# A change to a kernel

A Trainium2 kernel in raw Bass. Each change is traced through the code before it is run; then its result is given, and at the end why.

## The inputs

From the reference program:

~~~python
kernel_name = 'mk_adj_resnorm_d2_adj_r2_fb0e44'
_drawn_inputs = setup_inputs
def setup_inputs(seed: int=0):
    np.random.seed(seed)
    _w = jnp.asarray
    def _rec_inputs():
        import jax
        import jax.numpy as jnp
        _gk = jax.random.key(seed)
        x = -0.0002928 + 1 * jax.random.normal(jax.random.fold_in(_gk, 1), (32, 256, 256), jnp.float32)
        _w = (1.0 + jnp.arange(256, dtype=jnp.float32)) ** (-0.5)
        _w = _w / _w.mean()
        _pij = jnp.clip(0.015625 * _w[:, None] * _w[None, :], 0.0, 1.0)
        _a = jax.random.uniform(jax.random.fold_in(_gk, 2), (32, 256, 256)) < _pij
        _a = jnp.logical_or(_a, jnp.swapaxes(_a, -1, -2))
        _a = jnp.logical_or(_a, jnp.eye(256, dtype=bool))
        _af = _a.astype(jnp.float32)
        _af = _af * jax.random.uniform(jax.random.fold_in(_gk, 3), (32, 256, 256), jnp.float32, 0.05, 1)
        adj = _af
        return (x, adj)
    x, adj = _rec_inputs()
    def _L0_gnn_setup():
        import jax, jax.numpy as jnp
        import numpy as np
        B, N, DIN, DOUT, K = (4, 1024, 256, 256, 3)
        key = jax.random.key(seed)
        ks = jax.random.split(key, 8)
        X = jax.random.normal(ks[0], (B, N, DIN), dtype=jnp.float32)
        A = jax.random.uniform(ks[1], (B, N, N), dtype=jnp.float32)
        Wv = jax.random.normal(ks[2], (DIN, DOUT), dtype=jnp.float32) * 0.02
        bv = jax.random.normal(ks[3], (DOUT,), dtype=jnp.float32) * 0.02
        aw = jax.random.normal(ks[4], (2 * DOUT, 1), dtype=jnp.float32) * 0.05
        ab = jax.random.normal(ks[5], (1,), dtype=jnp.float32) * 0.05
        Wk = jax.random.normal(ks[6], (K, DIN, DOUT), dtype=jnp.float32) * 0.02
        bk = jax.random.normal(ks[7], (K, DOUT), dtype=jnp.float32) * 0.02
        return {'X': X, 'A': A, 'Wv': Wv, 'bv': bv, 'aw': aw, 'ab': ab, 'Wk': Wk, 'bk': bk}
    _L0_gnn_all = _L0_gnn_setup()
    _L0_gnn_in = {k: v for k, v in _L0_gnn_all.items() if k in ('Wv', 'bv', 'aw', 'ab', 'Wk', 'bk')}
    del _L0_gnn_all
    def _L1_gnn_setup():
        import jax, jax.numpy as jnp
        import numpy as np
        EPS = 1e-06
        key = jax.random.key(seed)
        k1, k2, k3 = jax.random.split(key, 3)
        B, N, F, O = (8, 2048, 256, 256)
        x = jax.random.normal(k1, (B, N, F), dtype=jnp.float32)
        adj = jax.random.uniform(k2, (B, N, N), dtype=jnp.float32)
        W = jax.random.normal(k3, (O, 2 * F), dtype=jnp.float32) * (1.0 / np.sqrt(2 * F))
        return {'x': x, 'adj': adj, 'W': W}
    _L1_gnn_all = _L1_gnn_setup()
    _L1_gnn_in = {k: v for k, v in _L1_gnn_all.items() if k in ('W',)}
    del _L1_gnn_all
    return {'x': x, 'adj': adj, 'L0_gnn_Wv': _L0_gnn_in['Wv'], 'L0_gnn_bv': _L0_gnn_in['bv'], 'L0_gnn_aw': _L0_gnn_in['aw'], 'L0_gnn_ab': _L0_gnn_in['ab'], 'L0_gnn_Wk': _L0_gnn_in['Wk'], 'L0_gnn_bk': _L0_gnn_in['bk'], 'L1_gnn_W': _L1_gnn_in['W']}
def setup_inputs(seed=0):
    import zlib
    import numpy as np
    out = dict(_drawn_inputs(seed))
    spreads = {}
    factors = {'L0_gnn_Wv': 3.249, 'L0_gnn_bv': 8.0, 'L0_gnn_aw': 3.373}
    for name, (base, spread) in spreads.items():
        noise = np.random.default_rng([zlib.crc32(name.encode()), seed]).standard_normal(out[name].shape)
        drawn = base * np.exp(spread * noise) if base else spread * noise
        out[name] = jnp.asarray(drawn.astype(out[name].dtype))
    for name, factor in factors.items():
        out[name] = (out[name] * factor).astype(out[name].dtype)
    return out
~~~

## The kernel

This version passes the check below. Parts that the changes do not touch are left out, as marked.

~~~python
import concourse.bass as bass
from concourse import mybir
from contextlib import ExitStack
def build(nc, x_in, adj_in, wv_in, bv_in, aw_in, ab_in, wk_in, bk_in, w1_in, out):
    f32, f32r = mybir.dt.float32, mybir.dt.float32r
    ALU, ACT, AX = mybir.AluOpType, mybir.ActivationFunctionType, mybir.AxisListType
    GRAPHS, N, D = x_in.shape
    P = 128
    NB = N // P
    DB = D // P
    LN_EPS, SUM_EPS, DEG_EPS, SLOPE = 1e-5, 1e-12, 1e-6, 0.2
    COLS = 4
    SJ, SI, SI_SLOPED = 0, 1, 2
    TILE = 32
    UNROLL = 4
    TILED = 2
    LAST = GRAPHS - 1
    FIRST_LOOPED = 2
    LOOPED = (GRAPHS - 2 - FIRST_LOOPED) // UNROLL * UNROLL
    AFTER = range(FIRST_LOOPED + LOOPED, LAST)
    CLOCK_TRANSPOSES = 8, 8, 4
    x_rows = x_in.rearrange("g (b p) d -> g p b d", p=P)
# ... lines 23 to 25 left out
    def here(base, c):
        return not isinstance(base, int) or 0 <= c < GRAPHS
    def done(base, c):
        return base + (c + 1)
# ... lines 30 to 35 left out
    def landed(base, c, transfers=1):
        return base * (8 * transfers) + 16 * transfers * (c // 2 + 1)
    ctx = ExitStack()
    with ctx:
        def sb(name, shape, dt=f32):
            return ctx.enter_context(nc.sbuf_tensor(name, shape, dt))
        def sem(name):
            return ctx.enter_context(nc.semaphore(name))
# ... lines 44 to 47 left out
        xt_hi, xt_lo = sb("xt_hi", [P, 2, DB, N], f32r), sb("xt_lo", [P, 2, DB, N], f32r)
# ... lines 49 to 57 left out
        y1 = sb("y1", [P, NB, D])
        x1 = sb("x1", [P, 2, NB, D])
        y2 = sb("y2", [P, NB, D])
        res = sb("res", [P, 2, NB, D])
# ... lines 62 to 66 left out
        mv1, mv2 = sb("mv1", [P, NB, 2]), sb("mv2", [P, NB, 2])
        ln_var, ln_rstd, ln_shift = (sb(f"ln_{name}", [P, 2, NB]) for name in ("var", "rstd", "shift"))
        w2_hi, w2_lo = sb("w2_hi", [P, DB, D + COLS], f32r), sb("w2_lo", [P, DB, D + COLS], f32r)
        w10_hi, w10_lo = sb("w10_hi", [P, DB, 2 * D], f32r), sb("w10_lo", [P, DB, 2 * D], f32r)
        wax_hi, wax_lo = sb("wax_hi", [P, DB, 2 * D], f32r), sb("wax_lo", [P, DB, 2 * D], f32r)
        wk = sb("wk", [P, 3, DB, D])
# ... lines 73 to 80 left out
        minus_half, minus_one, ln_eps = sb("minus_half", [P, NB]), sb("minus_one", [P, NB]), sb("ln_eps", [P, NB])
        ident = sb("ident", [P, P])
        def bank(name, shape):
            return ctx.enter_context(nc.psum_tensor(name, shape, f32))
        u_ps = bank("u_ps", [P, 2, 512])
        vh_ps = bank("vh_ps", [P, 2, 512])
        go_ps = bank("go_ps", [P, 2, 512])
        ta_ps = bank("ta_ps", [P, 2, 256])
        tb_ps = bank("tb_ps", [P, 2, 256])
        sj_ps = u_ps[:, :, 384:512]
        v_ps, h_ps = vh_ps[:, :, 0:D], vh_ps[:, :, D:2 * D]
        g_ps, o_ps = go_ps[:, :, 0:D], go_ps[:, :, D:2 * D]
        s_x = [sem(f"s_x{i}") for i in range(2)]
        s_xs = [sem(f"s_xs{i}") for i in range(2)]
        s_adj = [sem(f"s_adj{i}") for i in range(2)]
        s_res = [sem(f"s_res{i}") for i in range(2)]
        s_last = sem("s_last")
        s_wk = [sem(f"s_wk{i}") for i in range(3)]
        s_wcat, s_wv, s_const_in, s_bk = sem("s_wcat"), sem("s_wv"), sem("s_const_in"), sem("s_bk")
        s_ident0, s_ident, s_half = sem("s_ident0"), sem("s_ident"), sem("s_half")
        s_wt = sem("s_wt")
        a_w = sem("a_w")
        W2, W2_COLS, W1, W0, WX, WA = range(1, 7)
        g_w, v_w = sem("g_w"), sem("v_w")
# ... lines 105 to 108 left out
        a_xt, a_u, a_tt, a_bt = sem("a_xt"), sem("a_u"), sem("a_tt"), sem("a_bt")
        a_v, a_x1t, a_g, a_exp, a_deg = sem("a_v"), sem("a_x1t"), sem("a_g"), sem("a_exp"), sem("a_deg")
        p_xt, v_xt, xt_split = sem("p_xt"), sem("v_xt"), sem("xt_split")
        v_u, v_tt, v_bt = sem("v_u"), sem("v_tt"), sem("v_bt")
        v_v, v_x1t, v_g = sem("v_v"), sem("v_x1t"), sem("v_g")
        v_degc, v_deg = sem("v_degc"), sem("v_deg")
        v_alpha, v_sum, v_inv, v_exp = sem("v_alpha"), sem("v_sum"), sem("v_inv"), sem("v_exp")
        p_vh0 = sem("p_vh0")
        v_scores = sem("v_scores")
        v_hb, v_y1, v_mv1 = sem("v_hb"), sem("v_y1"), sem("v_mv1")
        v_y2, v_mv2 = sem("v_y2"), sem("v_mv2")
        g_t, g_badj, g_x1, g_res = sem("g_t"), sem("g_badj"), sem("g_x1"), sem("g_res")
        g_scales, v_x1, v_res = sem("g_scales"), sem("v_x1"), sem("v_res")
        block = ctx.enter_context(nc.Block())
        @block.sync
        def _(sp):
            def load_x(base, c):
                if here(base, c):
                    if here(base, c - 2):
                        sp.wait_ge(v_y1, done(base, c - 2))
                    sp.dma_start(x[:, c % 2], x_rows[base + c]).then_inc(s_x[c % 2], 16)
            def load_tiles(base, c):
                if here(base, c):
                    if here(base, c - 2 - TILED):
                        sp.wait_ge(v_xt, done_tiled(base, c - 2))
                    for t in range(P // TILE):
                        sp.dma_start(xs[t * TILE:(t + 1) * TILE, c % 2], x_tiles[base + c, t]).then_inc(s_xs[c % 2], 16)
            def load_adj(base, c):
                if not here(base, c):
                    return
                if here(base, c - 2):
                    sp.wait_ge(v_alpha, done(base, c - 2))
                    sp.wait_ge(g_badj, done(base, c - 2))
                sp.dma_start(adj[:, c % 2], adj_rows[base + c]).then_inc(s_adj[c % 2], 16)
            def store(base, c):
                if here(base, c):
                    sp.wait_ge(g_res, done(base, c))
                    sp.dma_start(out_rows[base + c], res[:, c % 2]).then_inc(s_res[c % 2], 16)
            def iteration(base, k):
                load_tiles(base, k + 2)
                load_adj(base, k + 2)
                load_x(base, k + 1)
                store(base, k - 2)
            def load_wk(i):
                sp.dma_start(wk[:, i], wk_in[i].rearrange("(b p) d -> p b d", p=P)).then_inc(s_wk[i], 16)
            load_x(0, 0)
            load_wk(2)
            load_x(0, 1)
            sp.dma_start(bv[:], bv_in.rearrange("(one d) -> one d", one=1).broadcast_to([P, D])).then_inc(s_const_in, 16)
            sp.dma_start(ab[:], ab_in.rearrange("(one d) -> one d", one=1).broadcast_to([P, 1])).then_inc(s_const_in, 16)
            load_wk(1)
            load_wk(0)
            load_adj(0, 0)
            load_tiles(0, 2)
            sp.dma_start(wcat[:], w1_in.rearrange("(b p) f -> p b f", p=P)).then_inc(s_wcat, 16)
            load_adj(0, 1)
            sp.dma_start(bk[:], bk_in.rearrange("(one k) d -> one k d", one=1).broadcast_to([P, 3, D])).then_inc(s_bk, 16)
            load_adj(0, 2)
            iteration(0, 1)
            with sp.Fori(0, LOOPED // UNROLL) as group:
                for k in range(FIRST_LOOPED, FIRST_LOOPED + UNROLL):
                    iteration(group * UNROLL, k)
            for k in AFTER:
                iteration(0, k)
            store(0, LAST - 2)
            store(0, LAST - 1)
            sp.wait_ge(g_res, done(0, LAST))
            sp.dma_start(out_rows[LAST, :, 0], res[:, LAST % 2, 0]).then_inc(s_last, 16)
            sp.wait_ge(s_res[(LAST - 1) % 2], landed(0, LAST - 1))
            sp.wait_ge(s_res[LAST % 2], landed(0, LAST - 2))
            sp.wait_ge(s_last, 16 * NB)
        @block.gpsimd
        def _(gp):
            nc.gpsimd.memset(ident[:], 0.0).then_inc(s_ident0, 1)
            nc.gpsimd.memset(minus_half[:], -0.5).then_inc(s_half, 1)
            nc.gpsimd.memset(minus_one[:], -1.0).then_inc(s_half, 1)
            nc.gpsimd.memset(ln_eps[:], LN_EPS).then_inc(s_half, 1)
            gp.wait_ge(s_ident0, 1)
            nc.gpsimd.affine_select(out=ident[:], in_=ident[:], compare_op=ALU.not_equal, fill=1.0, base=0,
                                    pattern=[[-1, P]], channel_multiplier=1).then_inc(s_ident, 1)
            gp.wait_ge(s_half, 3)
            def row_scales(layer, mv):
                nc.gpsimd.tensor_tensor(ln_var[:, layer], mv[:, :, 1], ln_eps[:], ALU.add)
                nc.gpsimd.tensor_tensor(ln_shift[:, layer], mv[:, :, 0], minus_one[:], ALU.mult)
                gp.drain()
                nc.gpsimd.tensor_tensor(ln_rstd[:, layer], ln_var[:, layer], minus_half[:], ALU.pow)
                gp.drain()
                return nc.gpsimd.tensor_tensor(ln_shift[:, layer], ln_shift[:, layer], ln_rstd[:, layer], ALU.mult)
            def normalise(layer, mv, src, dst, finished):
                row_scales(layer, mv)
                gp.drain()
                for b in range(NB):
                    last = nc.gpsimd.tensor_scalar(dst[:, b], src[:, b], ln_rstd[:, layer, b:b + 1], ln_shift[:, layer, b:b + 1],
                                                   ALU.mult, ALU.add)
                last.then_inc(finished, 1)
            def normalise_block0(nth, src, dst, finished):
                row_scales(0, mv1).then_inc(g_scales, 1)
                gp.wait_ge(g_scales, nth)
                nc.gpsimd.tensor_scalar(dst[:, 0], src[:, 0], ln_rstd[:, 0, 0:1], ln_shift[:, 0, 0:1],
                                        ALU.mult, ALU.add).then_inc(finished, 1)
            def split_xt(base, c):
                if here(base, c):
                    gp.wait_ge(a_xt, done(base, c))
                    nc.gpsimd.tensor_tensor(xt_lo[:, c % 2], xt[:], xt_hi[:, c % 2].bitcast(f32),
                                            ALU.subtract).then_inc(xt_split, 1)
            def scale_t(base, c):
                if here(base, c):
                    gp.wait_ge(v_inv, done(base, c))
                    nc.gpsimd.tensor_tensor(trans[:], trans[:], row_inv[:, :, None].broadcast_to([P, NB, N]),
                                            ALU.mult).then_inc(g_t, 1)
            def make_b(base, c):
                if here(base, c):
                    gp.wait_ge(v_deg, done(base, c))
                    if here(base, c - 1):
                        gp.wait_ge(p_bt, done(base, c - 1))
                    nc.gpsimd.tensor_tensor(badj[:], adj[:, c % 2],
                                            deg_inv[:, :, None].broadcast_to([P, NB, N]), ALU.mult).then_inc(g_badj, 1)
            def normalise_first(base, c):
                gp.wait_ge(v_mv1, done(base, c))
                normalise(0, mv1, y1[:], x1[:, c % 2], g_x1)
            def normalise_second(base, c):
                if here(base, c):
                    gp.wait_ge(v_mv2, done(base, c))
                    if here(base, c - 2):
                        gp.wait_ge(s_res[c % 2], landed(base, c - 2))
                    normalise(1, mv2, y2[:], res[:, c % 2], g_res)
            def iteration(base, k):
                make_b(base, k)
                normalise_second(base, k - 2)
                split_xt(base, k + 2)
                scale_t(base, k + 1)
                normalise_first(base, k)
            for nth, lo, hi, part in ((W2, w2_lo, w2_hi, 2), (W1, w10_lo[:, :, 0:D], w10_hi[:, :, 0:D], 1),
                                      (W0, w10_lo[:, :, D:2 * D], w10_hi[:, :, D:2 * D], 0)):
                gp.wait_ge(a_w, nth)
                nc.gpsimd.tensor_tensor(lo[:, :, 0:D], wk[:, part], hi[:, :, 0:D].bitcast(f32),
                                        ALU.subtract).then_inc(g_w, 1)
            make_b(0, 0)
            scale_t(0, 0)
            split_xt(0, 2)
            scale_t(0, 1)
            make_b(0, 1)
            normalise_first(0, 0)
            split_xt(0, 3)
            scale_t(0, 2)
# ... lines 254 to 256 left out
                    iteration(group * UNROLL, k)
            for k in AFTER:
                iteration(0, k)
            make_b(0, LAST)
            normalise_second(0, LAST - 2)
            gp.wait_ge(v_mv1, done(0, LAST))
            normalise_block0(1, y1[:], x1[:, LAST % 2], g_x1)
            normalise_second(0, LAST - 1)
            gp.wait_ge(v_mv1, done(0, LAST) + 1)
            gp.wait_ge(s_res[LAST % 2], landed(0, LAST - 2))
            normalise_block0(2, y1[:], res[:, LAST % 2], g_res)
        @block.scalar
        def _(act):
            def high(dst, src, finished):
                nc.scalar.activation(dst, src, ACT.Copy).then_inc(finished, 1)
            act.dma_start(wv[:], wv_in.rearrange("(b p) d -> p b d", p=P)).then_inc(s_wv, 16)
            act.dma_start(aw[:], aw_in.rearrange("(h d) one -> one h d", d=D).broadcast_to([P, 2, D])).then_inc(s_wv, 16)
            def exponentials(base, c):
                if not here(base, c):
                    return
                act.wait_ge(p_sj, done(base, c))
                for b in range(NB):
                    nc.scalar.activation(steep[:, b].rearrange("p (j q) -> p j q", q=P), sj_ps, ACT.Exp,
                                         bias=scores[:, b, SI:SI + 1])
                    last = nc.scalar.activation(gentle[:, b].rearrange("p (j q) -> p j q", q=P), sj_ps, ACT.Exp,
                                                bias=scores[:, b, SI_SLOPED:SI_SLOPED + 1], scale=SLOPE)
                last.then_inc(a_exp, 1)
            def degrees(base, c):
                if here(base, c):
                    act.wait_ge(s_adj[c % 2], landed(base, c))
                    for b in range(NB):
                        last = nc.scalar.activation(deg_scratch[:, b], adj[:, c % 2, b], ACT.Copy,
                                                    accum_out=deg[:, b:b + 1])
                    last.then_inc(a_deg, 1)
            def high_xt(base, c):
                if here(base, c):
                    act.wait_ge(v_xt, done_tiled(base, c))
                    high(xt_hi[:, c % 2], xt[:], a_xt)
            def high_u(base, c):
                if here(base, c):
                    act.wait_ge(p_u, done(base, c))
                    high(u_hi[:, c % 2], u_ps[:, :, 0:D], a_u)
            def high_t(base, c):
                act.wait_ge(p_tt, done(base, c))
                high(tt_hi[:], tb_ps[:], a_tt)
            def high_v(base, c):
                act.wait_ge(p_v, done(base, c))
                high(v_hi[:], v_ps, a_v)
            def high_b(base, c, b_bank=tb_ps):
                act.wait_ge(p_bt, done(base, c))
                high(bt_hi[:, c % 2], b_bank[:], a_bt)
            def high_x1(base, c):
                act.wait_ge(p_x1t, done(base, c))
                high(x1t_hi[:], ta_ps[:], a_x1t)
            def high_g(base, c, g_bank=g_ps):
                for b in range(NB):
                    act.wait_ge(p_g, done_block(base, c, b))
                    high(g_hi[:, b], g_bank[:, b], a_g)
            def iteration(base, k):
                high_t(base, k)
                high_u(base, k + 1)
                high_x1(base, k - 1)
                high_v(base, k)
                high_b(base, k)
                exponentials(base, k + 1)
                high_g(base, k - 1)
                high_xt(base, k + 2)
                degrees(base, k + 1)
            def high_first_xt(c):
                act.wait_ge(p_xt, done(0, c))
                high(xt_hi[:, c], tb_ps[:], a_xt)
            high_first_xt(0)
            act.wait_ge(s_wk[2], 16)
            high(w2_hi[:, :, 0:D], wk[:, 2], a_w)
            act.wait_ge(s_cols, 1)
            high(w2_hi[:, :, D:D + COLS], w2s[:], a_w)
            high_first_xt(1)
            for half, part in enumerate((1, 0)):
                act.wait_ge(s_wk[part], 16)
                high(w10_hi[:, :, half * D:(half + 1) * D], wk[:, part], a_w)
            exponentials(0, 0)
            high_u(0, 0)
            degrees(0, 0)
            high_u(0, 1)
            high_t(0, 0)
            exponentials(0, 1)
            act.wait_ge(p_vh0, 1)
            high_xt(0, 2)
            high_b(0, 0, ta_ps)
            act.wait_ge(v_deg, done(0, 0))
            degrees(0, 1)
            high_v(0, 0)
            act.wait_ge(s_wt, 1)
            high(wax_hi[:, :, D:2 * D], g_ps, a_w)
            high(wax_hi[:, :, 0:D], o_ps, a_w)
            high_u(0, 2)
            high_t(0, 1)
            high_v(0, 1)
            high_b(0, 1)
            high_x1(0, 0)
            exponentials(0, 2)
            high_g(0, 0)
            high_xt(0, 3)
# ... lines 360 to 368 left out
            high_b(0, LAST)
            high_g(0, LAST - 1)
            for b, bank_of in enumerate((ta_ps, tb_ps)):
                act.wait_ge(p_x1t, done(0, LAST) + b)
                high(x1t_hi[:, b], bank_of[:, b], a_x1t)
            high_g(0, LAST, v_ps)
            act.wait_ge(v_res, 1)
            act.dma_start(out_rows[LAST, :, 1], res[:, LAST % 2, 1]).then_inc(s_last, 16)
        @block.vector
        def _(dve):
            def low(dst, src, hi, finished):
                nc.vector.tensor_tensor(dst, src, hi.bitcast(f32), ALU.subtract).then_inc(finished, 1)
            def score_columns():
                nc.vector.memset(w2s[:], 0.0).then_inc(s_parts, 1)
                nc.vector.memset(score_const[:], 0.0).then_inc(s_parts, 1)
                dve.wait_ge(s_parts, 2)
                dve.wait_ge(s_wv, 16 * 2)
                for b in range(DB):
                    for col in (SJ, SI):
                        nc.vector.scalar_tensor_tensor(score_scratch[:, 2 * b + col], wv[:, b], 1.0, aw[:, col],
                                                       ALU.mult, ALU.mult,
                                                       accum_out=w2s[:, b, col:col + 1]).then_inc(s_parts, 1)
                dve.wait_ge(s_parts, 2 + 4)
                nc.vector.tensor_scalar(w2s[:, :, SI_SLOPED], w2s[:, :, SI], SLOPE, None, ALU.mult).then_inc(s_cols, 1)
            def score_constant():
                dve.wait_ge(s_const_in, 16 * 2)
                for col in (SJ, SI):
                    nc.vector.scalar_tensor_tensor(score_scratch[:, 4 + col], bv[:], 1.0, aw[:, col], ALU.mult,
                                                   ALU.mult, accum_out=const_parts[:, col:col + 1]).then_inc(s_parts, 1)
                dve.wait_ge(s_parts, 2 + 6)
                nc.vector.scalar_tensor_tensor(score_const[:, SI:SI + 1], const_parts[:, 0:1], ab[:],
                                               const_parts[:, 1:2], ALU.add, ALU.add).then_inc(s_const, 1)
                dve.wait_ge(s_const, 1)
                nc.vector.tensor_scalar(score_const[:, SI_SLOPED:SI_SLOPED + 1], score_const[:, SI:SI + 1], SLOPE,
                                        None, ALU.mult).then_inc(s_const, 1)
                dve.wait_ge(s_const, 2)
            def summed_biases():
                dve.wait_ge(s_bk, 16)
                nc.vector.tensor_tensor(bias01[:], bk[:, 0], bk[:, 1], ALU.add).then_inc(s_bias01, 1)
                dve.wait_ge(s_bias01, 1)
                nc.vector.tensor_tensor(bias[:], bias01[:], bk[:, 2], ALU.add).then_inc(s_bias, 1)
                dve.wait_ge(s_bias, 1)
            def degrees(base, c):
                if here(base, c):
                    if here(base, c - 1):
                        dve.wait_ge(g_badj, done(base, c - 1))
                    dve.wait_ge(a_deg, done(base, c))
                    nc.vector.tensor_scalar(deg_inv[:], deg[:], DEG_EPS, None, ALU.max).then_inc(v_degc, 1)
                    dve.wait_ge(v_degc, done(base, c))
                    nc.vector.reciprocal(deg_inv[:], deg_inv[:]).then_inc(v_deg, 1)
            def score_sums():
                return nc.vector.tensor_tensor(scores[:], u_ps[:, :, D:D + COLS],
                                               score_const[:, None, :].broadcast_to([P, NB, COLS]), ALU.add)
            def split_u(base, c):
                if here(base, c):
                    dve.wait_ge(a_u, done(base, c))
                    score_sums()
                    low(u_lo[:, c % 2], u_ps[:, :, 0:D], u_hi[:, c % 2], v_u)
            def transpose_x(base, c):
                if here(base, c):
                    if here(base, c - 1 - TILED):
                        dve.wait_ge(xt_split, done(base, c - 1))
                    dve.wait_ge(s_xs[c % 2], landed_tiles(base, c))
                    nc.vector.transpose(xt[:].rearrange("p d n -> p (d n)"),
                                        xs[:, c % 2].rearrange("p d q b -> p (d q b)")).then_inc(v_xt, 1)
            def larger_exponential(base, c):
                if here(base, c):
                    dve.wait_ge(a_exp, done(base, c))
                    nc.vector.tensor_tensor(steep[:], steep[:], gentle[:], ALU.max).then_inc(v_exp, 1)
            def edge_weights(base, c):
                if here(base, c):
                    dve.wait_ge(v_exp, done(base, c))
                    dve.wait_ge(s_adj[c % 2], landed(base, c))
                    for b in range(NB):
                        last = nc.vector.scalar_tensor_tensor(trans[:, b], adj[:, c % 2, b], 1.0, steep[:, b],
                                                              ALU.mult, ALU.mult, accum_out=row_sum[:, b:b + 1])
                    last.then_inc(v_alpha, 1)
            def row_inverse(base, c):
                if here(base, c):
                    dve.wait_ge(v_alpha, done(base, c))
                    nc.vector.tensor_scalar(row_inv[:], row_sum[:], SUM_EPS, None, ALU.add).then_inc(v_sum, 1)
                    dve.wait_ge(v_sum, done(base, c))
                    nc.vector.reciprocal(row_inv[:], row_inv[:]).then_inc(v_inv, 1)
# ... lines 452 to 459 left out
            def low_t(base, c):
                dve.wait_ge(a_tt, done(base, c))
                low(tt_lo[:], tb_ps[:], tt_hi[:], v_tt)
            def low_v(base, c):
                dve.wait_ge(a_v, done(base, c))
                low(v_lo[:], v_ps, v_hi[:], v_v)
            def low_b(base, c, b_bank=tb_ps):
                dve.wait_ge(a_bt, done(base, c))
                low(bt_lo[:, c % 2], b_bank[:], bt_hi[:, c % 2], v_bt)
            def low_x1(base, c):
                dve.wait_ge(a_x1t, done(base, c))
                low(x1t_lo[:], ta_ps[:], x1t_hi[:], v_x1t)
            def low_g(base, c, g_bank=g_ps):
                for b in range(NB):
                    dve.wait_ge(a_g, done_block(base, c, b))
                    low(g_lo[:, b], g_bank[:, b], g_hi[:, b], v_g)
            def add_bias(base, c):
                dve.wait_ge(p_h, done(base, c))
                nc.vector.tensor_tensor(y1[:], h_ps, bias[:, None, :].broadcast_to([P, NB, D]),
                                        ALU.add).then_inc(v_hb, 1)
            def add_x(base, c):
                dve.wait_ge(v_hb, done(base, c))
                dve.wait_ge(s_x[c % 2], landed(base, c))
                nc.vector.scalar_tensor_tensor(y1[:], y1[:], 0.0, x[:, c % 2], ALU.max, ALU.add).then_inc(v_y1, 1)
                statistics(base, c, y1[:], v_y1, bn1[:], mv1[:], v_mv1)
            def add_x1(base, c):
                if here(base, c):
                    dve.wait_ge(p_o, done(base, c))
                    if here(base, c - 1):
                        dve.wait_ge(g_res, done(base, c - 1))
                    nc.vector.scalar_tensor_tensor(y2[:], o_ps, 0.0, x1[:, c % 2], ALU.max, ALU.add).then_inc(v_y2, 1)
                    statistics(base, c, y2[:], v_y2, bn2[:], mv2[:], v_mv2)
            def iteration(base, k):
# ... lines 493 to 502 left out
                edge_weights(base, k + 1)
                add_bias(base, k)
                row_inverse(base, k + 1)
                add_x(base, k)
            def low_first_xt(c):
                dve.wait_ge(a_xt, done(0, c))
                low(xt_lo[:, c], tb_ps[:], xt_hi[:, c], xt_split)
            low_first_xt(0)
            score_columns()
            dve.wait_ge(a_w, W2_COLS)
            low(w2_lo[:, :, D:D + COLS], w2s[:], w2_hi[:, :, D:D + COLS], v_w)
            score_constant()
            low_first_xt(1)
            dve.wait_ge(p_u, done(0, 0))
            score_sums().then_inc(v_scores, 1)
            larger_exponential(0, 0)
            dve.wait_ge(a_u, done(0, 0))
            low(u_lo[:, 0], u_ps[:, :, 0:D], u_hi[:, 0], v_u)
            edge_weights(0, 0)
            row_inverse(0, 0)
            degrees(0, 0)
            split_u(0, 1)
            transpose_x(0, 2)
            low_t(0, 0)
            larger_exponential(0, 1)
            edge_weights(0, 1)
            row_inverse(0, 1)
            low_b(0, 0, ta_ps)
            summed_biases()
            low_v(0, 0)
            degrees(0, 1)
            dve.wait_ge(a_w, WA)
            low(wax_lo[:, :, D:2 * D], g_ps, wax_hi[:, :, D:2 * D], v_w)
            add_bias(0, 0)
            low(wax_lo[:, :, 0:D], o_ps, wax_hi[:, :, 0:D], v_w)
            split_u(0, 2)
            add_x(0, 0)
            low_t(0, 1)
            low_v(0, 1)
            low_b(0, 1)
            low_x1(0, 0)
            transpose_x(0, 3)
            larger_exponential(0, 2)
            low_g(0, 0)
# ... lines 547 to 555 left out
            def last_statistics(written):
                for b in range(NB):
                    dve.wait_ge(written, done(0, LAST) + b)
                    nc.vector.bn_stats(bn1[:, b], y1[:, b])
                dve.drain()
                for b in range(NB):
                    last = nc.vector.bn_aggr(mv1[:, b], bn1[:, b])
                last.then_inc(v_mv1, 1)
            def normalise_block1(nth, dst, finished):
                dve.wait_ge(g_scales, nth)
                nc.vector.tensor_scalar(dst[:, 1], y1[:, 1], ln_rstd[:, 0, 1:2], ln_shift[:, 0, 1:2],
                                        ALU.mult, ALU.add).then_inc(finished, 1)
            degrees(0, LAST)
            low_t(0, LAST)
            add_x1(0, LAST - 2)
            low_v(0, LAST)
            low_x1(0, LAST - 1)
            for b in range(NB):
                dve.wait_ge(p_h, done(0, LAST) + b)
                nc.vector.tensor_tensor(y1[:, b], h_ps[:, b], bias[:], ALU.add).then_inc(v_hb, 1)
            dve.wait_ge(s_x[LAST % 2], landed(0, LAST))
            for b in range(NB):
                dve.wait_ge(v_hb, done(0, LAST) + b)
                nc.vector.scalar_tensor_tensor(y1[:, b], y1[:, b], 0.0, x[:, LAST % 2, b], ALU.max,
                                               ALU.add).then_inc(v_y1, 1)
            last_statistics(v_y1)
            low_b(0, LAST)
            low_g(0, LAST - 1)
            normalise_block1(1, x1[:, LAST % 2], v_x1)
            for b, bank_of in enumerate((ta_ps, tb_ps)):
                dve.wait_ge(a_x1t, done(0, LAST) + b)
                low(x1t_lo[:, b], bank_of[:, b], x1t_hi[:, b], v_x1t)
            add_x1(0, LAST - 1)
            low_g(0, LAST, v_ps)
            dve.wait_ge(g_x1, done(0, LAST))
            dve.wait_ge(v_x1, 1)
            for b in range(NB):
                dve.wait_ge(p_o, done(0, LAST) + b)
                nc.vector.scalar_tensor_tensor(y1[:, b], o_ps[:, b], 0.0, x1[:, LAST % 2, b], ALU.max,
                                               ALU.add).then_inc(v_y2, 1)
            last_statistics(v_y2)
            dve.wait_ge(s_res[LAST % 2], landed(0, LAST - 2))
            normalise_block1(2, res[:, LAST % 2], v_res)
        @block.tensor
        def _(pe):
            def product(dst, left, right, b, first, depth=range(2)):
                left_hi, left_lo = left
                right_hi, right_lo = right
                rows = slice(b * P, (b + 1) * P)
                for lh, rh in ((left_hi, right_lo), (left_lo, right_hi), (left_hi, right_hi)):
                    for kb in depth:
                        last = nc.tensor.matmul(dst, lh[:, kb, rows], rh[:, kb], start=first, stop=True,
                                                skip_group_check=True)
                        first = False
                return last
            def transposed(dst, src):
                for c in range(2):
                    for r in range(2):
                        last = nc.tensor.transpose(dst[:, c, r * P:(r + 1) * P], src[:, r, c * P:(c + 1) * P],
                                                   ident[:])
                return last
            def keep_clock(times):
                for _ in range(times):
                    nc.tensor.transpose(ta_ps[:, 0, 0:P], ident[:], ident[:])
            def u_product(base, c):
                if here(base, c):
                    pe.wait_ge(xt_split, done(base, c))
                    if here(base, c - 1):
                        pe.wait_ge(a_exp, done(base, c - 1))
                    for b in range(NB):
                        last = product(u_ps[:, b, 0:D + COLS], (xt_hi[:, c % 2], xt_lo[:, c % 2]), (w2_hi, w2_lo), b,
                                       True)
                    last.then_inc(p_u, 1)
            def broadcast_sj(base, c):
                if here(base, c):
                    if c == 0 and isinstance(base, int):
                        pe.wait_ge(v_scores, 1)
                    else:
                        pe.wait_ge(v_u, done(base, c))
                    for b in range(NB):
                        last = nc.tensor.transpose(sj_ps[:, b], scores[:, b, SJ:SJ + 1].broadcast_to([P, P]), ident[:])
                    last.then_inc(p_sj, 1)
            def transpose_b(base, c, b_bank=tb_ps):
                if here(base, c):
                    pe.wait_ge(g_badj, done(base, c))
                    transposed(b_bank, badj).then_inc(p_bt, 1)
            def transpose_t(base, c):
                if here(base, c):
                    pe.wait_ge(g_t, done(base, c))
                    if here(base, c - 1):
                        pe.wait_ge(v_bt, done(base, c - 1))
                    transposed(tb_ps, trans).then_inc(p_tt, 1)
            def vh_product(base, c):
                if here(base, c - 1):
                    pe.wait_ge(v_hb, done(base, c - 1))
                for b in range(NB):
                    product(vh_ps[:, b], (xt_hi[:, c % 2], xt_lo[:, c % 2]), (w10_hi, w10_lo), b, True)
                    if b == 0:
                        transpose_t(base, c)
            def tu_product(base, c):
                pe.wait_ge(v_tt, done(base, c))
                for b in range(NB):
                    last = product(v_ps[:, b], (tt_hi, tt_lo), (u_hi[:, c % 2], u_lo[:, c % 2]), b, False)
                last.then_inc(p_v, 1)
            def tv_product(base, c):
                pe.wait_ge(v_v, done(base, c))
                for b in range(NB):
                    last = product(h_ps[:, b], (tt_hi, tt_lo), (v_hi, v_lo), b, False)
                last.then_inc(p_h, 1)
            def transpose_x1(base, c):
                pe.wait_ge(g_x1, done(base, c))
                transposed(ta_ps, x1[:, c % 2]).then_inc(p_x1t, 1)
            def go_product(base, c):
                if here(base, c - 1):
                    pe.wait_ge(v_y2, done(base, c - 1))
                pe.wait_ge(v_x1t, done(base, c))
                for b in range(NB):
                    product(go_ps[:, b], (x1t_hi, x1t_lo), (wax_hi, wax_lo), b, True).then_inc(p_g, 1)
            def bg_product(base, c):
                pe.wait_ge(v_g, done_block(base, c, NB - 1))
                for b in range(NB):
                    last = product(o_ps[:, b], (bt_hi[:, c % 2], bt_lo[:, c % 2]), (g_hi, g_lo), b, False)
                last.then_inc(p_o, 1)
            def iteration(base, k):
                vh_product(base, k)
                u_product(base, k + 1)
                transpose_x1(base, k - 1)
                tu_product(base, k)
                broadcast_sj(base, k + 1)
                transpose_b(base, k)
                go_product(base, k - 1)
                tv_product(base, k)
                bg_product(base, k - 1)
            pe.wait_ge(s_ident, 1)
            keep_clock(CLOCK_TRANSPOSES[0])
            pe.wait_ge(s_x[0], 16)
            transposed(tb_ps, x[:, 0]).then_inc(p_xt, 1)
            keep_clock(CLOCK_TRANSPOSES[1])
            pe.wait_ge(xt_split, done(0, 0))
            pe.wait_ge(s_x[1], 16)
            transposed(tb_ps, x[:, 1]).then_inc(p_xt, 1)
            keep_clock(CLOCK_TRANSPOSES[2])
            pe.wait_ge(g_w, 1)
            pe.wait_ge(v_w, 1)
            u_product(0, 0)
            broadcast_sj(0, 0)
            pe.wait_ge(g_w, 3)
            product(vh_ps[:, 0], (xt_hi[:, 0], xt_lo[:, 0]), (w10_hi, w10_lo), 0, True)
            pe.wait_ge(v_u, done(0, 0))
            u_product(0, 1)
            product(vh_ps[:, 1], (xt_hi[:, 0], xt_lo[:, 0]), (w10_hi, w10_lo), 1, True).then_inc(p_vh0, 1)
            transpose_t(0, 0)
            broadcast_sj(0, 1)
            transpose_b(0, 0, ta_ps)
            pe.wait_ge(s_wcat, 16)
            transposed(g_ps, wcat[:, :, 0:D])
            transposed(o_ps, wcat[:, :, D:2 * D]).then_inc(s_wt, 1)
            tu_product(0, 0)
            u_product(0, 2)
            tv_product(0, 0)
            vh_product(0, 1)
            tu_product(0, 1)
            broadcast_sj(0, 2)
            transpose_b(0, 1)
            transpose_x1(0, 0)
            tv_product(0, 1)
            pe.wait_ge(v_w, 3)
            go_product(0, 0)
            bg_product(0, 0)
            with pe.Fori(0, LOOPED // UNROLL) as group:
                for k in range(FIRST_LOOPED, FIRST_LOOPED + UNROLL):
                    iteration(group * UNROLL, k)
            for k in AFTER:
# ... lines 729 to 731 left out
            transpose_x1(0, LAST - 1)
            pe.wait_ge(v_v, done(0, LAST))
            for b in range(NB):
                product(h_ps[:, b], (tt_hi, tt_lo), (v_hi, v_lo), b, False).then_inc(p_h, 1)
            transpose_b(0, LAST)
            go_product(0, LAST - 1)
            pe.wait_ge(g_x1, done(0, LAST))
            pe.wait_ge(v_x1, 1)
            pe.wait_ge(v_bt, done(0, LAST))
            for b, bank_of in enumerate((ta_ps, tb_ps)):
                for r in range(NB):
                    last = nc.tensor.transpose(bank_of[:, b, r * P:(r + 1) * P],
                                               x1[:, LAST % 2, r, b * P:(b + 1) * P], ident[:])
                last.then_inc(p_x1t, 1)
# ... lines 746 to 762 left out
_INS = ["x", "adj", "L0_gnn_Wv", "L0_gnn_bv", "L0_gnn_aw", "L0_gnn_ab", "L0_gnn_Wk", "L0_gnn_bk", "L1_gnn_W"]
def kernel(**inputs):
# ... lines 765 to 769 left out
    for name in _INS:
        a = np.ascontiguousarray(inputs[name])
        arrays[f"in_{name}"] = a
        args.append(nc.dram_tensor(f"in_{name}", a.shape, mybir.dt.from_np(a.dtype), kind="ExternalInput").ap())
    out = nc.dram_tensor("result", arrays["in_x"].shape, mybir.dt.float32, kind="ExternalOutput").ap()
# ... lines 775 to 778 left out
~~~

## The check

Each version is built for the chip and then run in the instruction-level simulator with its race detector on. The run must end, and the outputs must be finite and agree with the reference within bounds. A version can fail by a data race, a semaphore race, a deadlock, NaN or inf, wrong values, a read of memory that it has not written, or a refusal by the build. The simulator fills memory that was never written with NaN and refuses most reads of bytes that still belong to an earlier tile.

## Change 1, to the kernel above

~~~diff
--- before.py
+++ after.py
@@ -90,6 +90,7 @@
         sj_ps = u_ps[:, :, 384:512]
         v_ps, h_ps = vh_ps[:, :, 0:D], vh_ps[:, :, D:2 * D]
         g_ps, o_ps = go_ps[:, :, 0:D], go_ps[:, :, D:2 * D]
+        first_banks = tb_ps, ta_ps
         s_x = [sem(f"s_x{i}") for i in range(2)]
         s_xs = [sem(f"s_xs{i}") for i in range(2)]
         s_adj = [sem(f"s_adj{i}") for i in range(2)]
@@ -118,7 +119,7 @@
         v_hb, v_y1, v_mv1 = sem("v_hb"), sem("v_y1"), sem("v_mv1")
         v_y2, v_mv2 = sem("v_y2"), sem("v_mv2")
         g_t, g_badj, g_x1, g_res = sem("g_t"), sem("g_badj"), sem("g_x1"), sem("g_res")
-        g_scales, v_x1, v_res = sem("g_scales"), sem("v_x1"), sem("v_res")
+        g_rstd, v_x1, v_res = sem("g_rstd"), sem("v_x1"), sem("v_res")
         block = ctx.enter_context(nc.Block())
         @block.sync
         def _(sp):
@@ -172,7 +173,7 @@
                 iteration(0, k)
             store(0, LAST - 2)
             store(0, LAST - 1)
-            sp.wait_ge(g_res, done(0, LAST))
+            sp.wait_ge(v_res, 1)
             sp.dma_start(out_rows[LAST, :, 0], res[:, LAST % 2, 0]).then_inc(s_last, 16)
             sp.wait_ge(s_res[(LAST - 1) % 2], landed(0, LAST - 1))
             sp.wait_ge(s_res[LAST % 2], landed(0, LAST - 2))
@@ -187,25 +188,20 @@
             nc.gpsimd.affine_select(out=ident[:], in_=ident[:], compare_op=ALU.not_equal, fill=1.0, base=0,
                                     pattern=[[-1, P]], channel_multiplier=1).then_inc(s_ident, 1)
             gp.wait_ge(s_half, 3)
-            def row_scales(layer, mv):
+            def inverse_deviation(layer, mv):
                 nc.gpsimd.tensor_tensor(ln_var[:, layer], mv[:, :, 1], ln_eps[:], ALU.add)
+                gp.drain()
+                return nc.gpsimd.tensor_tensor(ln_rstd[:, layer], ln_var[:, layer], minus_half[:], ALU.pow)
+            def normalise(layer, mv, src, dst, finished):
                 nc.gpsimd.tensor_tensor(ln_shift[:, layer], mv[:, :, 0], minus_one[:], ALU.mult)
+                inverse_deviation(layer, mv)
                 gp.drain()
-                nc.gpsimd.tensor_tensor(ln_rstd[:, layer], ln_var[:, layer], minus_half[:], ALU.pow)
-                gp.drain()
-                return nc.gpsimd.tensor_tensor(ln_shift[:, layer], ln_shift[:, layer], ln_rstd[:, layer], ALU.mult)
-            def normalise(layer, mv, src, dst, finished):
-                row_scales(layer, mv)
+                nc.gpsimd.tensor_tensor(ln_shift[:, layer], ln_shift[:, layer], ln_rstd[:, layer], ALU.mult)
                 gp.drain()
                 for b in range(NB):
                     last = nc.gpsimd.tensor_scalar(dst[:, b], src[:, b], ln_rstd[:, layer, b:b + 1], ln_shift[:, layer, b:b + 1],
                                                    ALU.mult, ALU.add)
                 last.then_inc(finished, 1)
-            def normalise_block0(nth, src, dst, finished):
-                row_scales(0, mv1).then_inc(g_scales, 1)
-                gp.wait_ge(g_scales, nth)
-                nc.gpsimd.tensor_scalar(dst[:, 0], src[:, 0], ln_rstd[:, 0, 0:1], ln_shift[:, 0, 0:1],
-                                        ALU.mult, ALU.add).then_inc(finished, 1)
             def split_xt(base, c):
                 if here(base, c):
                     gp.wait_ge(a_xt, done(base, c))
@@ -238,13 +234,11 @@
                 split_xt(base, k + 2)
                 scale_t(base, k + 1)
                 normalise_first(base, k)
-            for nth, lo, hi, part in ((W2, w2_lo, w2_hi, 2), (W1, w10_lo[:, :, 0:D], w10_hi[:, :, 0:D], 1),
-                                      (W0, w10_lo[:, :, D:2 * D], w10_hi[:, :, D:2 * D], 0)):
-                gp.wait_ge(a_w, nth)
-                nc.gpsimd.tensor_tensor(lo[:, :, 0:D], wk[:, part], hi[:, :, 0:D].bitcast(f32),
-                                        ALU.subtract).then_inc(g_w, 1)
+            gp.wait_ge(a_w, W2)
+            nc.gpsimd.tensor_tensor(w2_lo[:, :, 0:D], wk[:, 2], w2_hi[:, :, 0:D].bitcast(f32),
+                                    ALU.subtract).then_inc(g_w, 1)
+            scale_t(0, 0)
             make_b(0, 0)
-            scale_t(0, 0)
             split_xt(0, 2)
             scale_t(0, 1)
             make_b(0, 1)
@@ -260,11 +254,10 @@
             make_b(0, LAST)
             normalise_second(0, LAST - 2)
             gp.wait_ge(v_mv1, done(0, LAST))
-            normalise_block0(1, y1[:], x1[:, LAST % 2], g_x1)
+            inverse_deviation(0, mv1).then_inc(g_rstd, 1)
             normalise_second(0, LAST - 1)
             gp.wait_ge(v_mv1, done(0, LAST) + 1)
-            gp.wait_ge(s_res[LAST % 2], landed(0, LAST - 2))
-            normalise_block0(2, y1[:], res[:, LAST % 2], g_res)
+            inverse_deviation(0, mv1).then_inc(g_rstd, 1)
         @block.scalar
         def _(act):
             def high(dst, src, finished):
@@ -324,7 +317,7 @@
                 degrees(base, k + 1)
             def high_first_xt(c):
                 act.wait_ge(p_xt, done(0, c))
-                high(xt_hi[:, c], tb_ps[:], a_xt)
+                high(xt_hi[:, c], first_banks[c][:], a_xt)
             high_first_xt(0)
             act.wait_ge(s_wk[2], 16)
             high(w2_hi[:, :, 0:D], wk[:, 2], a_w)
@@ -338,18 +331,18 @@
             high_u(0, 0)
             degrees(0, 0)
             high_u(0, 1)
+            act.wait_ge(p_vh0, 1)
+            high_xt(0, 2)
             high_t(0, 0)
             exponentials(0, 1)
-            act.wait_ge(p_vh0, 1)
-            high_xt(0, 2)
-            high_b(0, 0, ta_ps)
-            act.wait_ge(v_deg, done(0, 0))
-            degrees(0, 1)
             high_v(0, 0)
             act.wait_ge(s_wt, 1)
             high(wax_hi[:, :, D:2 * D], g_ps, a_w)
             high(wax_hi[:, :, 0:D], o_ps, a_w)
             high_u(0, 2)
+            act.wait_ge(v_deg, done(0, 0))
+            degrees(0, 1)
+            high_b(0, 0, ta_ps)
             high_t(0, 1)
             high_v(0, 1)
             high_b(0, 1)
@@ -372,7 +365,7 @@
                 act.wait_ge(p_x1t, done(0, LAST) + b)
                 high(x1t_hi[:, b], bank_of[:, b], a_x1t)
             high_g(0, LAST, v_ps)
-            act.wait_ge(v_res, 1)
+            act.wait_ge(v_res, 2)
             act.dma_start(out_rows[LAST, :, 1], res[:, LAST % 2, 1]).then_inc(s_last, 16)
         @block.vector
         def _(dve):
@@ -506,38 +499,42 @@
                 add_x(base, k)
             def low_first_xt(c):
                 dve.wait_ge(a_xt, done(0, c))
-                low(xt_lo[:, c], tb_ps[:], xt_hi[:, c], xt_split)
+                low(xt_lo[:, c], first_banks[c][:], xt_hi[:, c], xt_split)
+            score_columns()
             low_first_xt(0)
-            score_columns()
             dve.wait_ge(a_w, W2_COLS)
             low(w2_lo[:, :, D:D + COLS], w2s[:], w2_hi[:, :, D:D + COLS], v_w)
             score_constant()
             low_first_xt(1)
             dve.wait_ge(p_u, done(0, 0))
             score_sums().then_inc(v_scores, 1)
+            for half, part in enumerate((1, 0)):
+                dve.wait_ge(a_w, (W1, W0)[half])
+                low(w10_lo[:, :, half * D:(half + 1) * D], wk[:, part], w10_hi[:, :, half * D:(half + 1) * D], v_w)
             larger_exponential(0, 0)
             dve.wait_ge(a_u, done(0, 0))
             low(u_lo[:, 0], u_ps[:, :, 0:D], u_hi[:, 0], v_u)
             edge_weights(0, 0)
             row_inverse(0, 0)
             degrees(0, 0)
+            transpose_x(0, 2)
             split_u(0, 1)
-            transpose_x(0, 2)
             low_t(0, 0)
+            summed_biases()
             larger_exponential(0, 1)
+            low_v(0, 0)
             edge_weights(0, 1)
             row_inverse(0, 1)
-            low_b(0, 0, ta_ps)
-            summed_biases()
-            low_v(0, 0)
-            degrees(0, 1)
-            dve.wait_ge(a_w, WA)
+            dve.wait_ge(a_w, WX)
             low(wax_lo[:, :, D:2 * D], g_ps, wax_hi[:, :, D:2 * D], v_w)
             add_bias(0, 0)
+            degrees(0, 1)
+            add_x(0, 0)
+            split_u(0, 2)
+            low_t(0, 1)
+            dve.wait_ge(a_w, WA)
             low(wax_lo[:, :, 0:D], o_ps, wax_hi[:, :, 0:D], v_w)
-            split_u(0, 2)
-            add_x(0, 0)
-            low_t(0, 1)
+            low_b(0, 0, ta_ps)
             low_v(0, 1)
             low_b(0, 1)
             low_x1(0, 0)
@@ -561,10 +558,11 @@
                 for b in range(NB):
                     last = nc.vector.bn_aggr(mv1[:, b], bn1[:, b])
                 last.then_inc(v_mv1, 1)
-            def normalise_block1(nth, dst, finished):
-                dve.wait_ge(g_scales, nth)
-                nc.vector.tensor_scalar(dst[:, 1], y1[:, 1], ln_rstd[:, 0, 1:2], ln_shift[:, 0, 1:2],
-                                        ALU.mult, ALU.add).then_inc(finished, 1)
+            def normalise_last(nth, dst, finished):
+                dve.wait_ge(g_rstd, nth)
+                for b in range(NB):
+                    nc.vector.tensor_scalar(dst[:, b], y1[:, b], mv1[:, b, 0:1], ln_rstd[:, 0, b:b + 1],
+                                            ALU.subtract, ALU.mult).then_inc(finished, 1)
             degrees(0, LAST)
             low_t(0, LAST)
             add_x1(0, LAST - 2)
@@ -581,21 +579,20 @@
             last_statistics(v_y1)
             low_b(0, LAST)
             low_g(0, LAST - 1)
-            normalise_block1(1, x1[:, LAST % 2], v_x1)
+            normalise_last(1, x1[:, LAST % 2], v_x1)
             for b, bank_of in enumerate((ta_ps, tb_ps)):
                 dve.wait_ge(a_x1t, done(0, LAST) + b)
                 low(x1t_lo[:, b], bank_of[:, b], x1t_hi[:, b], v_x1t)
             add_x1(0, LAST - 1)
             low_g(0, LAST, v_ps)
-            dve.wait_ge(g_x1, done(0, LAST))
-            dve.wait_ge(v_x1, 1)
+            dve.wait_ge(v_x1, NB)
             for b in range(NB):
                 dve.wait_ge(p_o, done(0, LAST) + b)
                 nc.vector.scalar_tensor_tensor(y1[:, b], o_ps[:, b], 0.0, x1[:, LAST % 2, b], ALU.max,
                                                ALU.add).then_inc(v_y2, 1)
             last_statistics(v_y2)
             dve.wait_ge(s_res[LAST % 2], landed(0, LAST - 2))
-            normalise_block1(2, res[:, LAST % 2], v_res)
+            normalise_last(2, res[:, LAST % 2], v_res)
         @block.tensor
         def _(pe):
             def product(dst, left, right, b, first, depth=range(2)):
@@ -616,7 +613,7 @@
                 return last
             def keep_clock(times):
                 for _ in range(times):
-                    nc.tensor.transpose(ta_ps[:, 0, 0:P], ident[:], ident[:])
+                    nc.tensor.transpose(u_ps[:, 0, 0:P], ident[:], ident[:])
             def u_product(base, c):
                 if here(base, c):
                     pe.wait_ge(xt_split, done(base, c))
@@ -691,35 +688,36 @@
             pe.wait_ge(s_x[0], 16)
             transposed(tb_ps, x[:, 0]).then_inc(p_xt, 1)
             keep_clock(CLOCK_TRANSPOSES[1])
-            pe.wait_ge(xt_split, done(0, 0))
             pe.wait_ge(s_x[1], 16)
-            transposed(tb_ps, x[:, 1]).then_inc(p_xt, 1)
+            transposed(ta_ps, x[:, 1]).then_inc(p_xt, 1)
             keep_clock(CLOCK_TRANSPOSES[2])
             pe.wait_ge(g_w, 1)
             pe.wait_ge(v_w, 1)
             u_product(0, 0)
             broadcast_sj(0, 0)
-            pe.wait_ge(g_w, 3)
-            product(vh_ps[:, 0], (xt_hi[:, 0], xt_lo[:, 0]), (w10_hi, w10_lo), 0, True)
+            pe.wait_ge(v_w, 3)
+            for b in range(NB):
+                last = product(vh_ps[:, b], (xt_hi[:, 0], xt_lo[:, 0]), (w10_hi, w10_lo), b, True)
+            last.then_inc(p_vh0, 1)
             pe.wait_ge(v_u, done(0, 0))
             u_product(0, 1)
-            product(vh_ps[:, 1], (xt_hi[:, 0], xt_lo[:, 0]), (w10_hi, w10_lo), 1, True).then_inc(p_vh0, 1)
             transpose_t(0, 0)
             broadcast_sj(0, 1)
-            transpose_b(0, 0, ta_ps)
             pe.wait_ge(s_wcat, 16)
             transposed(g_ps, wcat[:, :, 0:D])
             transposed(o_ps, wcat[:, :, D:2 * D]).then_inc(s_wt, 1)
             tu_product(0, 0)
             u_product(0, 2)
             tv_product(0, 0)
+            transpose_b(0, 0, ta_ps)
             vh_product(0, 1)
             tu_product(0, 1)
             broadcast_sj(0, 2)
             transpose_b(0, 1)
+            pe.wait_ge(v_bt, done(0, 0))
             transpose_x1(0, 0)
             tv_product(0, 1)
-            pe.wait_ge(v_w, 3)
+            pe.wait_ge(v_w, 5)
             go_product(0, 0)
             bg_product(0, 0)
             with pe.Fori(0, LOOPED // UNROLL) as group:
@@ -735,8 +733,7 @@
                 product(h_ps[:, b], (tt_hi, tt_lo), (v_hi, v_lo), b, False).then_inc(p_h, 1)
             transpose_b(0, LAST)
             go_product(0, LAST - 1)
-            pe.wait_ge(g_x1, done(0, LAST))
-            pe.wait_ge(v_x1, 1)
+            pe.wait_ge(v_x1, NB)
             pe.wait_ge(v_bt, done(0, LAST))
             for b, bank_of in enumerate((ta_ps, tb_ps)):
                 for r in range(NB):
~~~

### Trace

1. The hunks, in order.
- `first_banks = tb_ps, ta_ps` is a new alias tuple, no new memory.
- `g_scales` becomes `g_rstd`.
- sync: the last store waits `v_res` 1 instead of `g_res`.
- gpsimd: `row_scales` splits into `inverse_deviation` and `normalise`, and `normalise_block0` goes. Only the w2 low part stays, so `g_w` ends at 1. `scale_t(0, 0)` now precedes `make_b(0, 0)`, and the tail increments `g_rstd` twice.
- scalar: the first x transposes read tb, then ta. The prologue moves `high_xt(0, 2)`, `high_b(0, 0, ta_ps)` and `degrees(0, 1)`. The tail waits `v_res` 2.
- vector: `score_columns` goes first, the w10 low parts arrive (`v_w` 2 and 3), and the prologue is reordered. `normalise_last` handles both blocks.
- tensor: `keep_clock` writes u_ps. x[:, 1] goes to ta. `p_vh0` follows both vh blocks. `transpose_b(0, 0, ta_ps)` moves after `tv_product(0, 0)`. A `v_bt` wait precedes `transpose_x1(0, 0)`, and `v_w` 5 gates `go_product`.

2. Start banks. `keep_clock` writes `u_ps[:, 0, 0:P]`, and nothing reads u_ps before `u_product(0, 0)` on the same engine overwrites it with `start=True`. The x[:, 1] transpose writes ta. The next ta writer is `transpose_b(0, 0, ta_ps)`, and before it `u_product(0, 1)` has waited `xt_split` 2, which `low_first_xt(1)` raises after the scalar read. The next tb writer is `transpose_t(0, 0)`, after `u_product(0, 0)` waited `xt_split` 1. Both banks are protected.

3. Weights. Scalar raises `a_w` in the order w2 (1), columns (2), W1 (3), W0 (4), g_ps copy (5 = WX), o_ps copy (6 = WA). Vector raises `v_w`: columns 1, w10 halves 2 and 3, wax 4 and 5. Tensor waits `v_w` 1, 3 and 5. `wk[:, 1]` and `wk[:, 0]` are read by vector after W1 and W0, which follow the `s_wk` waits. The new inputs are SBUF fp32 in matching shapes, and the counts agree.

4. xt slot 0. Does `high_xt(0, 2)` overwrite `xt_hi[:, 0]` too early? It waits `p_vh0`, now raised by the second vh block, and `u_product(0, 0)` is earlier on the tensor engine. `split_xt(0, 2)` waits `a_xt` 3, which follows. `transpose_x(0, 2)` precedes `split_u(0, 1)` on vector, so `v_xt` arrives. Its `xt_split` increment also follows both vector increments, through `v_xt`. No overlap.

5. First graph by hand. Vector: `v_scores`, w10 halves, `a_exp` 1, `a_u` 1, `v_u` 1, edge weights, `v_inv` 1, `a_deg` 1, `v_deg` 1. gpsimd: `g_t` 1, then `g_badj` 1, then `xt_split` 3. Tensor: `u_product(0, 1)`, `transpose_t(0, 0)` (`here(0, -1)` is false, so no `v_bt` wait), `broadcast_sj(0, 1)` on `v_u` 2. Scalar: `high_u(0, 1)`, `high_xt(0, 2)`, `high_t(0, 0)`, `exponentials(0, 1)`. Vector: `low_t(0, 0)`, biases, maximum, and `low_v(0, 0)` on `a_v` 1, which `tu_product(0, 0)` allows. `row_inverse(0, 1)` then gives `v_inv` 2. All of this can proceed.

6. Is the earlier read of g_ps safe? Vector now waits `a_w` WX and reads `g_ps`, while scalar may still run `high(wax_hi[:, :, 0:D], o_ps, a_w)`. `g_ps` and `o_ps` are columns 0:256 and 256:512 of the same two banks of `go_ps`. The Trainium skill's PSUM page counts two engines reading one bank and quadrant together as a collision. Before, WA ordered the pair; now nothing orders that read against scalar's. This is a real hazard on the chip, though it touches no common bytes and both sides only read. Whether the check reports it is not shown.

7. Second graph. Tensor goes on with `tv_product(0, 0)` (`v_v` 1, `p_h` 1), `transpose_b(0, 0, ta_ps)` on `g_badj` 1 (`p_bt` 1), then `vh_product(0, 1)`. That waits `v_hb` 1, which `add_bias(0, 0)` gives. After block 0 it calls `transpose_t(0, 1)`.
`transpose_t(0, 1)` waits `g_t` 2, which gpsimd gives after `v_inv` 2. Then `if here(base, c - 1): pe.wait_ge(v_bt, done(base, c - 1))`: `here(0, 0)` is true and `done(0, 0)` is 1, so tensor waits for `v_bt` 1.

8. Who gives `v_bt` 1? Only `low_b` passes `v_bt`, and its first call is `low_b(0, 0, ta_ps)`. The new vector order is `add_bias(0, 0)`, `degrees(0, 1)`, `add_x(0, 0)`, `split_u(0, 2)`, `low_t(0, 1)`, the WA wait and its low part, then `low_b(0, 0, ta_ps)`.
`degrees(0, 1)` waits `g_badj` 1 and `a_deg` 2. Scalar reaches its `degrees(0, 1)` after `high_u(0, 2)`, which needs `p_u` 3 from the earlier `u_product(0, 2)`. That arrives. `split_u(0, 2)` has `a_u` 3.
`low_t(0, 1)` then waits `a_tt` 2. Scalar's `high_t(0, 1)` comes after `high_b(0, 0, ta_ps)`, which can run, and waits `p_tt` 2. Only `transpose_t(0, 1)` raises `p_tt` to 2.

9. Could something else break that circle? Tensor holds at `v_bt` 1 in `transpose_t(0, 1)`, scalar at `p_tt` 2, and vector at `a_tt` 2 with `low_b(0, 0, ta_ps)` behind it in its own stream. Each waits for the next. `transpose_t` is untouched by the diff. The left-out vector lines after `row_inverse` are definitions, and those after `low_g(0, 0)` are issued later still, so they cannot raise `v_bt` in time. In the old order `low_b(0, 0, ta_ps)` stood before `low_t(0, 1)`. The added `v_bt` wait before `transpose_x1(0, 0)` is further on and does not loosen the one inside `transpose_t`. The circle has no exit.

10. Tail, briefly. `normalise_last` reads `mv1` and `ln_rstd` after `g_rstd`, which follows `v_mv1`. It computes (y − mean) × rstd, the same normalisation. `v_x1` and `v_res` reach 2, and block 0's store needs 1, its own increment. The second `inverse_deviation` is ordered behind the first use through `v_mv1`. Nothing here fails.

11. Weighing. The wait circle over `v_bt`, `p_tt` and `a_tt` holds on every schedule and comes in the prologue, before any output. The unordered read pair on the `go_ps` banks is met slightly earlier, but it is two reads of distinct bytes and depends on the detector counting them. The forecast is a deadlock, with a reported bank conflict as the lesser alternative.

Verdict before the run: it deadlocks (chance of passing: 2 in 100).

### Result

The version failed with a data race.

~~~text
PsumBankConflict: PSUM bank conflict (core 0): DVE READ(go_ps) and the earlier Activation READ(go_ps) both use PSUM bank 4, partitions 0-31, and nothing orders them: the earlier instruction is Activation instruction #25 and engine DVE is only synchronized with Activation instructions through #24.
Prior Instruction I-533 : ACT Activation out=[dt.float32r@wax_hi_set:[[1024, 128], [512, 2], [1, 256]]] in=[dt.float32@go_ps_set+256:[[1024, 128], [512, 2], [1, 256]], 0, 1, 0] func=ActivationFunctionType.Copy  update:S[a_w]++1
Current Instruction I-824 : DVE TensorTensor wait:S[a_w]>=5 out=[dt.float32r@wax_lo_set+256:[[1024, 128], [512, 2], [1, 256]]] in=[dt.float32@go_ps_set:[[1024, 128], [512, 2], [1, 256]], dt.float32@wax_hi_set+256:[[1024, 128], [512, 2], [1, 256]]] op=AluOpType.subtract  update:S[v_w]++1
~~~

## Trying a fix

Step 6 found it: Activation instruction #25 (I-533) is the `o_ps` copy, while I-824, the `g_ps` subtraction, waits `a_w` 5 and reaches #24 only, hence bank 4. Awaiting WA, 6, orders them. Steps 7 to 9's circle needs `low_b(0, 0, ta_ps)` before `low_t(0, 1)`.

~~~diff
--- before.py
+++ after.py
@@ -526,5 +526,5 @@
             edge_weights(0, 1)
             row_inverse(0, 1)
-            dve.wait_ge(a_w, WX)
+            dve.wait_ge(a_w, WA)
             low(wax_lo[:, :, D:2 * D], g_ps, wax_hi[:, :, D:2 * D], v_w)
             add_bias(0, 0)
@@ -532,8 +532,7 @@
             add_x(0, 0)
             split_u(0, 2)
+            low_b(0, 0, ta_ps)
             low_t(0, 1)
-            dve.wait_ge(a_w, WA)
             low(wax_lo[:, :, 0:D], o_ps, wax_hi[:, :, 0:D], v_w)
-            low_b(0, 0, ta_ps)
             low_v(0, 1)
             low_b(0, 1)
~~~

With `a_w` at 6 both scalar copies have finished before vector reads `go_ps`, and neither copy needs anything that vector issues later. The later wait for WA becomes redundant. `low_b(0, 0, ta_ps)` needs `a_bt` 1, which follows `p_bt` 1 without `transpose_t(0, 1)`, so `v_bt` reaches 1. `v_w` still ends at 5. A further hidden fault in the reordered prologue or the left-out lines remains the main risk, and a modest one. Chance of passing: 88 in 100.

The patched version passed the check.

The run confirms that the patched version passes; it was not run on a chip. It cures the fault: scalar's `o_ps` copy now completes before vector reads `g_ps`, giving up that overlap. Both edits ran together, so no run tested the move of `low_b(0, 0, ta_ps)` alone, and the deadlock was never reached. Against the circle alone, `transpose_t(0, 1)` could instead skip its `v_bt` wait, since the first B transpose uses `ta_ps`; it would leave the bank conflict.

## Why change 1 failed

Disjoint columns do not help. By the Trainium skill's PSUM page, any two engines on one bank and quadrant must be ordered, reads against reads included. Before the change, the WA wait stood in front of the `g_ps` read. A chip would be exposed too: that page records overlapping scalar and vector reads raising `PSUM_COLLISION` and mostly returning wrong data. Whether these two overlap in time on a chip is not run.

The trace in hindsight. Step 6 found the exact pair but ended with "Whether the check reports it is not shown". Step 11 then ranked it below the deadlock because it "depends on the detector counting them". The check lists a data race among its failures, the result files this bank conflict under that name, and the PSUM page includes two reads. The order is missing from the code itself, so it is missing on every schedule. It also stands ahead of the blocked point, since the vector engine issues the `g_ps` read before `low_t(0, 1)`. Step 11 itself says that the pair is met slightly earlier, yet it forecasts the later fault.

The circle in steps 7 to 9 stands by the printed code, though no run reached it. The patched version lacks it: `low_b(0, 0, ta_ps)` now precedes `low_t(0, 1)`, and scalar's `high_b(0, 0, ta_ps)` already preceded `high_t(0, 1)`. The B transpose that feeds them comes before `vh_product(0, 1)` on the tensor engine, so `v_bt` 1 no longer depends on `transpose_t(0, 1)`.

To carry over. When a change lowers a semaphore threshold before a PSUM read or write, list every access by the other engine to the same bank and quadrant that the higher value covered, reads and disjoint columns included. If a deadlock is also found, compare where each fault stands in issue order before ranking them.
